# A change to a kernel

A Trainium2 kernel in Tile. Each change is traced through the code before it is run; then its result is given, and at the end why.

## The inputs

The reference program's inputs, by name, type and shape:

~~~text
x: float32 [32, 256, 320]
ctx_2048: float32 [32, 77, 512]
L0_xattn_to_q_w: float32 [320, 320]
L0_xattn_to_k_w: float32 [512, 320]
L0_xattn_to_v_w: float32 [512, 320]
L0_xattn_to_k_object_w: float32 [512, 320]
L0_xattn_to_v_object_w: float32 [512, 320]
L0_xattn_to_k_others_w: float32 [512, 320]
L0_xattn_to_v_others_w: float32 [512, 320]
L0_xattn_to_k_ip_w: float32 [512, 320]
L0_xattn_to_v_ip_w: float32 [512, 320]
L0_xattn_to_out_w: float32 [320, 320]
L0_xattn_to_out_b: float32 [320]
L1_xattn_Wq: float32 [320, 320]
L1_xattn_Wk: float32 [320, 512]
L1_xattn_Wv: float32 [320, 512]
L1_xattn_Wk_ip: float32 [320, 512]
L1_xattn_Wv_ip: float32 [320, 512]
L1_xattn_Wo: float32 [320, 320]
L1_xattn_bo: float32 [320]
~~~

## The kernel

This version passes the check below.

~~~python
from contextlib import ExitStack
import numpy as np
import concourse.bacc as bacc
import concourse.bass as bass
import concourse.tile as tile
from concourse import mybir
from concourse._compat import with_exitstack
from concourse.bass_utils import run_bass_kernel_spmd
from concourse.masks import make_identity
F32 = mybir.dt.float32
AF = mybir.ActivationFunctionType
ALU = mybir.AluOpType
AX = mybir.AxisListType
B, S, C, CA, L = 32, 256, 320, 512, 77
HEADS, HD = 20, 16
P = 128
NB = 2
NT = NB * S
NX = 2 * NT + S
NP = B // NB
NG = 5
NKA = CA // P
SCALE = 1.0 / HD**0.5
AHEAD = 4
def units_in_order():
    order = [(p, 0) for p in range(AHEAD)]
    for p in range(NP):
        order.append((p, 1))
        if p + AHEAD < NP:
            order.append((p + AHEAD, 0))
    return order
@with_exitstack
def xattn_kernel(ctx: ExitStack, tc: tile.TileContext, xT, cT, weights, biases, outT):
    nc = tc.nc
    const = ctx.enter_context(tc.tile_pool(name="const", bufs=1))
    io = ctx.enter_context(tc.tile_pool(name="io", bufs=3))
    work = ctx.enter_context(tc.tile_pool(name="work", bufs=3))
    probs = ctx.enter_context(tc.tile_pool(name="probs", bufs=4))
    ps_s = ctx.enter_context(tc.tile_pool(name="ps_s", bufs=3, space=bass.MemoryType.PSUM))
    ps_x = ctx.enter_context(tc.tile_pool(name="ps_x", bufs=2, space=bass.MemoryType.PSUM))
    units = units_in_order()
    NU = len(units)
    xs, cs = {}, {}
    def load_x(p):
        x_sb = io.tile([P, NX], F32, tag="x", name=f"x_{p}", bufs=AHEAD + 4)
        nc.sync.dma_start(out=x_sb, in_=xT[p])
        xs[p] = x_sb
    def load_context(u):
        p = units[u][0]
        c_sb = cs[u] = io.tile([P, NKA, NB * L], F32, tag="c", name=f"c_{u}", bufs=3)
        nc.sync.dma_start(out=c_sb, in_=cT[:, p])
    w_sb = []
    def load_weights(layer):
        wq, wk, wv, wo = weights[layer]
        d = {}
        for name, src in (("k", wk), ("q", wq), ("v", wv), ("o", wo)):
            if name in "kv":
                d[name] = const.tile([P, NKA, C], F32, name=f"w{name}_{layer}")
                nc.sync.dma_start(out=d[name], in_=src.rearrange("(t p) n -> p t n", p=P))
                continue
            d[name] = const.tile([P, 2, C], F32, name=f"w{name}_{layer}")
            nc.sync.dma_start(out=d[name], in_=src[0 : 2 * P].rearrange("(t p) n -> p t n", p=P))
            part = d[name + "2"] = const.tile([P, NB, 2 * P], F32, name=f"w{name}2_{layer}")
            both = d[name + "22"] = const.tile([P, P], F32, name=f"w{name}22_{layer}")
            nc.gpsimd.memset(part, 0.0)
            nc.gpsimd.memset(both, 0.0)
            for b in range(NB):
                r = slice(64 * b, 64 * b + 64)
                nc.sync.dma_start(out=part[r, b, :], in_=src[2 * P : C, 0 : 2 * P])
                nc.sync.dma_start(out=both[r, r], in_=src[2 * P : C, 2 * P : C])
        bias = d["b"] = const.tile([P, 3], F32, name=f"b_{layer}")
        src = biases[layer]
        nc.sync.dma_start(
            out=bias[:, 0:2], in_=src[0 : 2 * P].rearrange("(t p) n -> p (t n)", p=P)
        )
        for b in range(NB):
            nc.sync.dma_start(out=bias[64 * b : 64 * b + 64, 2:3], in_=src[2 * P : C])
        w_sb.append(d)
    load_context(0)
    load_weights(0)
    for p in range(AHEAD):
        load_x(p)
    load_weights(1)
    ident = const.tile([P, P], F32, name="ident")
    make_identity(nc, ident)
    vpads, maxes = [], []
    for i in range(3):
        v = const.tile([P, NB, HEADS // 2, 2, 2, HD], F32, name=f"vpad_{i}")
        nc.gpsimd.memset(v, 1.0)
        vpads.append(v)
    for i in range(2):
        m = const.tile([P, NB, 2, P], F32, name=f"max_{i}")
        nc.gpsimd.memset(m, 0.0)
        maxes.append(m)
    ctx.enter_context(tc.manual_schedule())
    r32 = const.tile([P, 32], F32, name="r32")
    nc.vector.tensor_reduce(r32, ident.rearrange("p (j c) -> p c j", c=32), AX.X, ALU.add)
    masks = const.tile([P, 2], F32, name="masks")
    nc.vector.tensor_reduce(masks, r32.rearrange("p (e d) -> p e d", d=HD), AX.X, ALU.add)
    less = const.tile([P, 2], F32, name="less")
    for e in range(2):
        i = HD * (1 - e)
        nc.vector.tensor_scalar_mul(less[:, e : e + 1], r32[:, i : i + 1], -1.0)
    st = [{} for _ in units]
    def cols(t):
        return slice(t * NT, (t + 1) * NT) if t < 2 else slice(2 * NT, NX)
    def of_group(x, g):
        if g < 4:
            return x[:, (g // 2) * NT + (g % 2) * S : (g // 2) * NT + (g % 2 + 1) * S]
        return x[:, 2 * NT : NX]
    def project(ps, w, w2, w22, x, t):
        if t < 2:
            m = slice(t * P, (t + 1) * P)
            nc.tensor.matmul(ps, w[:, 0, m], x[:, 0:NT], start=True, stop=False)
            for b in range(NB):
                nc.tensor.matmul(
                    ps[:, b * S : (b + 1) * S], w2[:, b, m], x[:, 2 * NT : NX], start=False, stop=False
                )
            nc.tensor.matmul(ps, w[:, 1, m], x[:, NT : 2 * NT], start=False, stop=True)
            return
        for kc in range(2):
            for b in range(NB):
                nc.tensor.matmul(
                    ps[64 * b : 64 * b + 64, 0:S],
                    w[:, kc, 2 * P : C],
                    x[:, kc * NT + b * S : kc * NT + (b + 1) * S],
                    start=(kc == 0),
                    stop=False,
                )
        nc.tensor.matmul(ps[:, 0:S], w22, x[:, 2 * NT : NX], start=False, stop=True)
    def keys(u):
        p, layer = units[u]
        w, c_sb = w_sb[layer], cs[u]
        kT = st[u]["k"] = work.tile([P, 2, NG, L], F32, tag="kT", name=f"kT_{u}", bufs=3)
        ps = ps_x.tile([P, 512], F32, tag="x", name=f"psk_{u}")
        for t in range(2):
            for kc in range(NKA):
                nc.tensor.matmul(
                    ps[:, t * 2 * L : (t + 1) * 2 * L],
                    w["k"][:, kc, t * P : (t + 1) * P],
                    c_sb[:, kc, :],
                    start=(kc == 0),
                    stop=(kc == NKA - 1),
                )
        for kc in range(NKA):
            for b in range(NB):
                nc.tensor.matmul(
                    ps[64 * b : 64 * b + 64, 4 * L : 5 * L],
                    w["k"][:, kc, 2 * P : C],
                    c_sb[:, kc, b * L : (b + 1) * L],
                    start=(kc == 0),
                    stop=(kc == NKA - 1),
                )
        src = ps[:, 0 : NG * L].rearrange("p (g k) -> p g k", k=L)
        for e in range(2):
            nc.vector.tensor_scalar_mul(kT[:, e], src, masks[:, e : e + 1])
        kM = st[u]["km"] = work.tile([P, 2, NG, L], F32, tag="kM", name=f"kM_{u}", bufs=3)
        for e in range(2):
            nc.gpsimd.tensor_scalar_add(kM[:, e], kT[:, e], less[:, e : e + 1])
    def queries(u, t):
        p, layer = units[u]
        w = w_sb[layer]
        if t == 0:
            st[u]["q"] = [
                work.tile([P, NX], F32, tag=f"q{e}", name=f"q{e}_{u}", bufs=3) for e in range(2)
            ]
        ps = ps_x.tile([P, 512], F32, tag="x", name=f"psq_{u}_{t}")
        project(ps, w["q"], w["q2"], w["q22"], xs[p], t)
        n = NT if t < 2 else S
        q0, q1 = st[u]["q"]
        nc.scalar.copy(q0[:, cols(t)], ps[:, 0:n])
        if t == 2:
            nc.sync.dma_start(out=q1, in_=q0)
    def vals(u, b):
        p, layer = units[u]
        w, c_sb = w_sb[layer], cs[u]
        vpad = st[u]["v"] = vpads[u % 3]
        ps = ps_x.tile([P, 512], F32, tag="x", name=f"psv_{u}_{b}")
        for kc in range(NKA):
            nc.tensor.matmul(
                ps[:L, :C],
                c_sb[:, kc, b * L : (b + 1) * L],
                w["v"][:, kc, :],
                start=(kc == 0),
                stop=(kc == NKA - 1),
            )
        nc.scalar.copy(
            vpad[:L, b].rearrange("p r e a d -> p r (e a) d")[:, :, 0:4:3, :],
            ps[:L, :C].rearrange("p (r e d) -> p r e d", e=2, d=HD),
        )
    def maxima(u, g):
        q0, kT, mx = st[u]["q"][0], st[u]["k"], maxes[u % 2]
        t, b = (g // 2, g % 2) if g < 4 else (2, 0)
        q = of_group(q0, g)
        ps = [ps_s.tile([P, 2, 512], F32, tag="s", name=f"psm_{u}_{g}_{h}") for h in range(2)]
        for c in range(S // P):
            for j in range(4):
                r = slice(32 * j, 32 * j + 32)
                nc.tensor.matmul(
                    ps[j // 2][:, j % 2, c * 2 * L : (c + 1) * 2 * L],
                    q[r, c * P : (c + 1) * P],
                    kT[r, :, g, :],
                    start=True,
                    stop=True,
                )
        for h in range(2):
            nc.vector.tensor_reduce(
                mx[:, b].rearrange("p c (j i) -> p j c i", i=32)[
                    :, 2 * h : 2 * h + 2, :, 2 * t : 2 * t + 2
                ],
                ps[h][:, :, : 4 * L].rearrange("p j (c e k) -> p j c e k", e=2, k=L),
                AX.X,
                ALU.max,
            )
    def turn(u):
        mx = maxes[u % 2]
        ps = ps_x.tile([P, 512], F32, tag="x", name=f"pst_{u}")
        for b in range(NB):
            for c in range(S // P):
                i = (2 * b + c) * P
                nc.tensor.transpose(ps[:, i : i + P], mx[:, b, c, :], ident)
        mT = work.tile([P, NB, S], F32, tag="mT", name=f"mT_{u}", bufs=2)
        nc.scalar.copy(mT.rearrange("p b n -> p (b n)"), ps)
        rows = mT.rearrange("(j i) b n -> i j b n", i=32)
        for e in range(2):
            q = st[u]["q"][e].rearrange("(j i) n -> i j n", i=32)[HD * (1 - e)]
            for t in range(2):
                nc.sync.dma_start(out=q[:, cols(t)], in_=rows[2 * t + e].rearrange("j b n -> j (b n)"))
            nc.sync.dma_start(out=q[:, cols(2)], in_=rows[4 + e, :, 0])
    def scores(u, g):
        kM = st[u]["km"]
        ps = [ps_s.tile([P, 2, 512], F32, tag="s", name=f"pss_{u}_{g}_{h}") for h in range(2)]
        for e in range(2):
            q = of_group(st[u]["q"][e], g)
            for j in range(4):
                r = slice(32 * j, 32 * j + 32)
                nc.tensor.matmul(
                    ps[j // 2][:L, j % 2, e * S : (e + 1) * S], kM[r, e, g, :], q[r, :],
                    start=True, stop=True,
                )
        for h in range(2):
            pT = probs.tile([P, 2, 512], F32, tag="pT", name=f"pT_{u}_{g}_{h}")
            nc.scalar.activation(pT[:L], ps[h][:L], AF.Exp, scale=SCALE)
            st[u]["p", g, h] = pT
    def values(u, g):
        vpad = st[u]["v"]
        if g == 0:
            st[u]["o"] = work.tile([P, NX], F32, tag="oT", name=f"oT_{u}", bufs=2)
        po = ps_x.tile([P, 2, S], F32, tag="x", name=f"po_{u}_{g}")
        pTs = [st[u].pop(("p", g, h)) for h in range(2)]
        for e in range(2):
            for j in range(4):
                if g < 4:
                    b, pair = g % 2, 4 * (g // 2) + j
                else:
                    b, pair = j // 2, 8 + j % 2
                nc.tensor.matmul(
                    po[32 * j : 32 * j + 32, e, :],
                    vpad[:L, b, pair, e].rearrange("p a d -> p (a d)"),
                    pTs[j // 2][:L, j % 2, e * S : (e + 1) * S],
                    start=True,
                    stop=True,
                )
        turned = work.tile([P, 2 * (S + HD)], F32, tag="turned", name=f"turned_{u}_{g}", bufs=2)
        nc.vector.transpose(turned[:, 0 : 2 * S], po.rearrange("p e n -> p (e n)"))
        sums = turned[:, HD : 2 * S - HD].rearrange("p (e n) -> p e n", e=2)[:, :, 0 : S - HD : 32]
        inv = work.tile([P, 2, S // 32], F32, tag="inv", name=f"inv_{u}_{g}", bufs=2)
        nc.vector.reciprocal(inv, sums)
        outs = turned.rearrange("p (e n) -> p e n", e=2)[:, :, 0:S]
        outs = outs.rearrange("p e (q r) -> p e q r", r=32)[:, :, :, 0:HD]
        normal = work.tile([P, S // 32, 2, HD], F32, tag="normal", name=f"normal_{u}_{g}", bufs=2)
        nc.vector.tensor_tensor(
            normal.rearrange("p q e d -> p e q d"),
            outs,
            inv.unsqueeze(3).broadcast_to([P, 2, S // 32, HD]),
            ALU.mult,
        )
        nc.vector.transpose(of_group(st[u]["o"], g), normal.rearrange("p q e d -> p (q e d)"))
    def finish(u, t):
        p, layer = units[u]
        w, x_sb, oT = w_sb[layer], xs[p], st[u]["o"]
        ps = ps_x.tile([P, 512], F32, tag="x", name=f"psy_{u}_{t}")
        project(ps, w["o"], w["o2"], w["o22"], oT, t)
        n = NT if t < 2 else S
        nc.vector.scalar_tensor_tensor(
            x_sb[:, cols(t)], ps[:, 0:n], w["b"][:, t : t + 1], x_sb[:, cols(t)], ALU.add, ALU.add
        )
        if t < 2:
            return
        if layer == 1:
            nc.sync.dma_start(out=outT[p], in_=x_sb)
        st[u].clear()
    place = {}
    def at(slot, where, step):
        place.setdefault((slot, where), []).append(step)
    for u, (p, layer) in enumerate(units):
        s = NG * u
        if layer == 0 and p >= AHEAD:
            at(s - 17, "load", lambda p=p: load_x(p))
        if u > 0:
            at(s - 14, "load", lambda u=u: load_context(u))
        at(s - 10, "late", lambda u=u: keys(u))
        for t in range(3):
            at(s - 9 + t, "early", lambda u=u, t=t: queries(u, t))
        for b in range(NB):
            at(s - 6 + b, "early", lambda u=u, b=b: vals(u, b))
        for g in range(NG):
            at(s - 7 + g, "maxima", lambda u=u, g=g: maxima(u, g))
            at(s + g, "scores", lambda u=u, g=g: scores(u, g))
            at(s + g + 1, "values", lambda u=u, g=g: values(u, g))
        at(s - 2, "late", lambda u=u: turn(u))
        for t in range(3):
            at(s + NG + 1 + t, "late", lambda u=u, t=t: finish(u, t))
    order = ("load", "scores", "early", "maxima", "values", "late")
    for slot in range(min(s for s, _ in place), max(s for s, _ in place) + 1):
        for where in order:
            for step in place.get((slot, where), ()):
                step()
def to_columns(x):
    a = x.reshape(NP, NB, S, C).transpose(0, 3, 1, 2)
    main = a[:, : 2 * P].reshape(NP, 2, P, NT).transpose(0, 2, 1, 3).reshape(NP, P, 2 * NT)
    rest = a[:, 2 * P :].transpose(0, 2, 1, 3).reshape(NP, P, S)
    return np.concatenate([main, rest], axis=2)
def from_columns(y):
    main = y[:, :, : 2 * NT].reshape(NP, P, 2, NT).transpose(0, 2, 1, 3).reshape(NP, 2 * P, NB, S)
    rest = y[:, :, 2 * NT :].reshape(NP, NB, C - 2 * P, S).transpose(0, 2, 1, 3)
    a = np.concatenate([main, rest], axis=1)
    return np.ascontiguousarray(a.transpose(0, 2, 3, 1)).reshape(B, S, C)
def kernel(
    x,
    ctx_2048,
    L0_xattn_to_q_w,
    L0_xattn_to_k_w,
    L0_xattn_to_v_w,
    L0_xattn_to_k_object_w,
    L0_xattn_to_v_object_w,
    L0_xattn_to_k_others_w,
    L0_xattn_to_v_others_w,
    L0_xattn_to_k_ip_w,
    L0_xattn_to_v_ip_w,
    L0_xattn_to_out_w,
    L0_xattn_to_out_b,
    L1_xattn_Wq,
    L1_xattn_Wk,
    L1_xattn_Wv,
    L1_xattn_Wk_ip,
    L1_xattn_Wv_ip,
    L1_xattn_Wo,
    L1_xattn_bo,
):
    x, ctx = np.asarray(x), np.asarray(ctx_2048)
    arrays = {
        "xT": to_columns(x),
        "cT": ctx.reshape(NP, NB * L, NKA, P).transpose(3, 0, 2, 1),
        "wq0": np.asarray(L0_xattn_to_q_w),
        "wk0": np.asarray(L0_xattn_to_k_w),
        "wv0": np.asarray(L0_xattn_to_v_w),
        "wo0": np.asarray(L0_xattn_to_out_w),
        "b0": np.asarray(L0_xattn_to_out_b).reshape(C, 1),
        "wq1": np.asarray(L1_xattn_Wq).T,
        "wk1": np.asarray(L1_xattn_Wk).T,
        "wv1": np.asarray(L1_xattn_Wv).T,
        "wo1": np.asarray(L1_xattn_Wo).T,
        "b1": np.asarray(L1_xattn_bo).reshape(C, 1),
    }
    arrays = {f"in_{k}_dram": np.ascontiguousarray(v) for k, v in arrays.items()}
    nc = bacc.Bacc("TRN2", target_bir_lowering=False, num_devices=1)
    t = {
        k[3:-5]: nc.dram_tensor(k, v.shape, mybir.dt.from_np(v.dtype), kind="ExternalInput").ap()
        for k, v in arrays.items()
    }
    outT = nc.dram_tensor("out_0_dram", (NP, P, NX), F32, kind="ExternalOutput").ap()
    with tile.TileContext(nc) as tc:
        xattn_kernel(
            tc,
            t["xT"],
            t["cT"],
            [[t[f"w{n}{i}"] for n in "qkvo"] for i in range(2)],
            [t["b0"], t["b1"]],
            outT,
        )
    r = run_bass_kernel_spmd(nc, [arrays], core_ids=[0])
    return from_columns(r.results[0]["out_0_dram"])
~~~

## The check

Each version is built for the chip and then run in the instruction-level simulator with its race detector on. The run must end, and the outputs must be finite and agree with the reference within bounds. A version can fail by a data race, a semaphore race, a deadlock, NaN or inf, wrong values, a read of memory that it has not written, or a refusal by the build. The simulator fills memory that was never written with NaN and refuses most reads of bytes that still belong to an earlier tile. Tile gives a tile its slot at its first write; tiles of one tag take their slots in the order in which the code first writes them, while other ready work may be reordered; a deadlock over slots is found when the kernel is built. The race detector takes semaphore waits and drains, with what follows from them, as order. Queue order serves between TensorE's matmuls and transposes, except in the row-tile case below; on another engine it does not order a compute instruction's write after an earlier compute instruction's read, whatever the distance. It also counts as data races, when nothing orders them, two engines on one PSUM bank and 32-partition quadrant, reads included; two matmuls from different row tiles of one tiling mode into one bank and quadrant; and two Pool instructions in which different Q7 cores both read or both write the same 16 partitions, the cores being counted from each operand's start partition. A wait on an engine's compute instruction covers its earlier compute instructions. Most reads of SBUF or PSUM bytes last written under another tensor's name are refused, padding included.

## Change 1, to the kernel above

~~~diff
--- before.py
+++ after.py
@@ -35,11 +35,12 @@
     const = ctx.enter_context(tc.tile_pool(name="const", bufs=1))
     io = ctx.enter_context(tc.tile_pool(name="io", bufs=3))
     work = ctx.enter_context(tc.tile_pool(name="work", bufs=3))
-    probs = ctx.enter_context(tc.tile_pool(name="probs", bufs=4))
-    ps_s = ctx.enter_context(tc.tile_pool(name="ps_s", bufs=3, space=bass.MemoryType.PSUM))
-    ps_x = ctx.enter_context(tc.tile_pool(name="ps_x", bufs=2, space=bass.MemoryType.PSUM))
+    probs = ctx.enter_context(tc.tile_pool(name="probs", bufs=8))
+    psum = ctx.enter_context(tc.tile_pool(name="psum", bufs=8, space=bass.MemoryType.PSUM))
     units = units_in_order()
     NU = len(units)
+    def bank(name):
+        return psum.tile([P, 512], F32, tag="bank", name=name)
     xs, cs = {}, {}
     def load_x(p):
         x_sb = io.tile([P, NX], F32, tag="x", name=f"x_{p}", bufs=AHEAD + 4)
@@ -60,13 +61,12 @@
                 continue
             d[name] = const.tile([P, 2, C], F32, name=f"w{name}_{layer}")
             nc.sync.dma_start(out=d[name], in_=src[0 : 2 * P].rearrange("(t p) n -> p t n", p=P))
-            part = d[name + "2"] = const.tile([P, NB, 2 * P], F32, name=f"w{name}2_{layer}")
+            part = d[name + "2"] = const.tile([P, 2 * P], F32, name=f"w{name}2_{layer}")
             both = d[name + "22"] = const.tile([P, P], F32, name=f"w{name}22_{layer}")
-            nc.gpsimd.memset(part, 0.0)
             nc.gpsimd.memset(both, 0.0)
             for b in range(NB):
                 r = slice(64 * b, 64 * b + 64)
-                nc.sync.dma_start(out=part[r, b, :], in_=src[2 * P : C, 0 : 2 * P])
+                nc.sync.dma_start(out=part[r, :], in_=src[2 * P : C, 0 : 2 * P])
                 nc.sync.dma_start(out=both[r, r], in_=src[2 * P : C, 2 * P : C])
         bias = d["b"] = const.tile([P, 3], F32, name=f"b_{layer}")
         src = biases[layer]
@@ -108,16 +108,24 @@
         if g < 4:
             return x[:, (g // 2) * NT + (g % 2) * S : (g // 2) * NT + (g % 2 + 1) * S]
         return x[:, 2 * NT : NX]
-    def project(ps, w, w2, w22, x, t):
-        if t < 2:
-            m = slice(t * P, (t + 1) * P)
-            nc.tensor.matmul(ps, w[:, 0, m], x[:, 0:NT], start=True, stop=False)
-            for b in range(NB):
-                nc.tensor.matmul(
-                    ps[:, b * S : (b + 1) * S], w2[:, b, m], x[:, 2 * NT : NX], start=False, stop=False
-                )
-            nc.tensor.matmul(ps, w[:, 1, m], x[:, NT : 2 * NT], start=False, stop=True)
-            return
+    def project(ps, w, w2, x):
+        for b0, start in ((0, True), (1, False)):
+            for t in range(2):
+                b = (b0 + t) % 2
+                nc.tensor.matmul(
+                    ps[t][:, b * S : (b + 1) * S],
+                    w2[64 * b : 64 * b + 64, t * P : (t + 1) * P],
+                    x[64 * b : 64 * b + 64, 2 * NT : NX],
+                    start=start,
+                    stop=False,
+                )
+        for t in range(2):
+            for kc in range(2):
+                nc.tensor.matmul(
+                    ps[t], w[:, kc, t * P : (t + 1) * P], x[:, kc * NT : (kc + 1) * NT],
+                    start=False, stop=(kc == 1),
+                )
+    def project_rest(ps, w, w22, x):
         for kc in range(2):
             for b in range(NB):
                 nc.tensor.matmul(
@@ -132,7 +140,7 @@
         p, layer = units[u]
         w, c_sb = w_sb[layer], cs[u]
         kT = st[u]["k"] = work.tile([P, 2, NG, L], F32, tag="kT", name=f"kT_{u}", bufs=3)
-        ps = ps_x.tile([P, 512], F32, tag="x", name=f"psk_{u}")
+        ps = bank(f"psk_{u}")
         for t in range(2):
             for kc in range(NKA):
                 nc.tensor.matmul(
@@ -157,25 +165,29 @@
         kM = st[u]["km"] = work.tile([P, 2, NG, L], F32, tag="kM", name=f"kM_{u}", bufs=3)
         for e in range(2):
             nc.gpsimd.tensor_scalar_add(kM[:, e], kT[:, e], less[:, e : e + 1])
-    def queries(u, t):
+    def queries(u):
         p, layer = units[u]
         w = w_sb[layer]
-        if t == 0:
-            st[u]["q"] = [
-                work.tile([P, NX], F32, tag=f"q{e}", name=f"q{e}_{u}", bufs=3) for e in range(2)
-            ]
-        ps = ps_x.tile([P, 512], F32, tag="x", name=f"psq_{u}_{t}")
-        project(ps, w["q"], w["q2"], w["q22"], xs[p], t)
-        n = NT if t < 2 else S
+        q0, _ = st[u]["q"] = [
+            work.tile([P, NX], F32, tag=f"q{e}", name=f"q{e}_{u}", bufs=3) for e in range(2)
+        ]
+        ps = [bank(f"psq_{u}_{t}") for t in range(2)]
+        project(ps, w["q"], w["q2"], xs[p])
+        for t in range(2):
+            nc.scalar.copy(q0[:, cols(t)], ps[t])
+    def queries_rest(u):
+        p, layer = units[u]
+        w = w_sb[layer]
         q0, q1 = st[u]["q"]
-        nc.scalar.copy(q0[:, cols(t)], ps[:, 0:n])
-        if t == 2:
-            nc.sync.dma_start(out=q1, in_=q0)
+        ps = bank(f"psq_{u}_2")
+        project_rest(ps, w["q"], w["q22"], xs[p])
+        nc.scalar.copy(q0[:, cols(2)], ps[:, 0:S])
+        nc.sync.dma_start(out=q1, in_=q0)
     def vals(u, b):
         p, layer = units[u]
         w, c_sb = w_sb[layer], cs[u]
         vpad = st[u]["v"] = vpads[u % 3]
-        ps = ps_x.tile([P, 512], F32, tag="x", name=f"psv_{u}_{b}")
+        ps = bank(f"psv_{u}_{b}")
         for kc in range(NKA):
             nc.tensor.matmul(
                 ps[:L, :C],
@@ -192,29 +204,28 @@
         q0, kT, mx = st[u]["q"][0], st[u]["k"], maxes[u % 2]
         t, b = (g // 2, g % 2) if g < 4 else (2, 0)
         q = of_group(q0, g)
-        ps = [ps_s.tile([P, 2, 512], F32, tag="s", name=f"psm_{u}_{g}_{h}") for h in range(2)]
+        ps = [bank(f"psm_{u}_{g}_{j}") for j in range(4)]
         for c in range(S // P):
             for j in range(4):
                 r = slice(32 * j, 32 * j + 32)
                 nc.tensor.matmul(
-                    ps[j // 2][:, j % 2, c * 2 * L : (c + 1) * 2 * L],
+                    ps[j][:, c * 2 * L : (c + 1) * 2 * L],
                     q[r, c * P : (c + 1) * P],
                     kT[r, :, g, :],
                     start=True,
                     stop=True,
                 )
-        for h in range(2):
+        for j in range(4):
+            i = 32 * j + 2 * t
             nc.vector.tensor_reduce(
-                mx[:, b].rearrange("p c (j i) -> p j c i", i=32)[
-                    :, 2 * h : 2 * h + 2, :, 2 * t : 2 * t + 2
-                ],
-                ps[h][:, :, : 4 * L].rearrange("p j (c e k) -> p j c e k", e=2, k=L),
+                mx[:, b, :, i : i + 2],
+                ps[j][:, : 4 * L].rearrange("p (c e k) -> p c e k", e=2, k=L),
                 AX.X,
                 ALU.max,
             )
     def turn(u):
         mx = maxes[u % 2]
-        ps = ps_x.tile([P, 512], F32, tag="x", name=f"pst_{u}")
+        ps = bank(f"pst_{u}")
         for b in range(NB):
             for c in range(S // P):
                 i = (2 * b + c) * P
@@ -229,25 +240,24 @@
             nc.sync.dma_start(out=q[:, cols(2)], in_=rows[4 + e, :, 0])
     def scores(u, g):
         kM = st[u]["km"]
-        ps = [ps_s.tile([P, 2, 512], F32, tag="s", name=f"pss_{u}_{g}_{h}") for h in range(2)]
+        ps = [bank(f"pss_{u}_{g}_{j}") for j in range(4)]
         for e in range(2):
             q = of_group(st[u]["q"][e], g)
             for j in range(4):
                 r = slice(32 * j, 32 * j + 32)
                 nc.tensor.matmul(
-                    ps[j // 2][:L, j % 2, e * S : (e + 1) * S], kM[r, e, g, :], q[r, :],
+                    ps[j][:L, e * S : (e + 1) * S], kM[r, e, g, :], q[r, :],
                     start=True, stop=True,
                 )
-        for h in range(2):
-            pT = probs.tile([P, 2, 512], F32, tag="pT", name=f"pT_{u}_{g}_{h}")
-            nc.scalar.activation(pT[:L], ps[h][:L], AF.Exp, scale=SCALE)
-            st[u]["p", g, h] = pT
+        st[u]["p", g] = [probs.tile([P, 512], F32, tag="pT", name=f"pT_{u}_{g}_{j}") for j in range(4)]
+        for j in range(4):
+            nc.scalar.activation(st[u]["p", g][j][:L], ps[j][:L], AF.Exp, scale=SCALE)
     def values(u, g):
         vpad = st[u]["v"]
         if g == 0:
             st[u]["o"] = work.tile([P, NX], F32, tag="oT", name=f"oT_{u}", bufs=2)
-        po = ps_x.tile([P, 2, S], F32, tag="x", name=f"po_{u}_{g}")
-        pTs = [st[u].pop(("p", g, h)) for h in range(2)]
+        po = bank(f"po_{u}_{g}")
+        pT = st[u].pop(("p", g))
         for e in range(2):
             for j in range(4):
                 if g < 4:
@@ -255,14 +265,14 @@
                 else:
                     b, pair = j // 2, 8 + j % 2
                 nc.tensor.matmul(
-                    po[32 * j : 32 * j + 32, e, :],
+                    po[32 * j : 32 * j + 32, e * S : (e + 1) * S],
                     vpad[:L, b, pair, e].rearrange("p a d -> p (a d)"),
-                    pTs[j // 2][:L, j % 2, e * S : (e + 1) * S],
+                    pT[j][:L, e * S : (e + 1) * S],
                     start=True,
                     stop=True,
                 )
         turned = work.tile([P, 2 * (S + HD)], F32, tag="turned", name=f"turned_{u}_{g}", bufs=2)
-        nc.vector.transpose(turned[:, 0 : 2 * S], po.rearrange("p e n -> p (e n)"))
+        nc.vector.transpose(turned[:, 0 : 2 * S], po)
         sums = turned[:, HD : 2 * S - HD].rearrange("p (e n) -> p e n", e=2)[:, :, 0 : S - HD : 32]
         inv = work.tile([P, 2, S // 32], F32, tag="inv", name=f"inv_{u}_{g}", bufs=2)
         nc.vector.reciprocal(inv, sums)
@@ -276,42 +286,51 @@
             ALU.mult,
         )
         nc.vector.transpose(of_group(st[u]["o"], g), normal.rearrange("p q e d -> p (q e d)"))
-    def finish(u, t):
-        p, layer = units[u]
-        w, x_sb, oT = w_sb[layer], xs[p], st[u]["o"]
-        ps = ps_x.tile([P, 512], F32, tag="x", name=f"psy_{u}_{t}")
-        project(ps, w["o"], w["o2"], w["o22"], oT, t)
+    def add(u, t, ps):
+        p, layer = units[u]
+        x = xs[p][:, cols(t)]
         n = NT if t < 2 else S
         nc.vector.scalar_tensor_tensor(
-            x_sb[:, cols(t)], ps[:, 0:n], w["b"][:, t : t + 1], x_sb[:, cols(t)], ALU.add, ALU.add
+            x, ps[:, 0:n], w_sb[layer]["b"][:, t : t + 1], x, ALU.add, ALU.add
         )
-        if t < 2:
-            return
+    def finish(u):
+        w = w_sb[units[u][1]]
+        ps = [bank(f"psy_{u}_{t}") for t in range(2)]
+        project(ps, w["o"], w["o2"], st[u]["o"])
+        for t in range(2):
+            add(u, t, ps[t])
+    def finish_rest(u):
+        p, layer = units[u]
+        w = w_sb[layer]
+        ps = bank(f"psy_{u}_2")
+        project_rest(ps, w["o"], w["o22"], st[u]["o"])
+        add(u, 2, ps)
         if layer == 1:
-            nc.sync.dma_start(out=outT[p], in_=x_sb)
+            nc.sync.dma_start(out=outT[p], in_=xs[p])
         st[u].clear()
     place = {}
     def at(slot, where, step):
         place.setdefault((slot, where), []).append(step)
     for u, (p, layer) in enumerate(units):
         s = NG * u
+        last = u == NU - 1
         if layer == 0 and p >= AHEAD:
-            at(s - 17, "load", lambda p=p: load_x(p))
+            at(s - 14, "load", lambda p=p: load_x(p))
         if u > 0:
-            at(s - 14, "load", lambda u=u: load_context(u))
-        at(s - 10, "late", lambda u=u: keys(u))
-        for t in range(3):
-            at(s - 9 + t, "early", lambda u=u, t=t: queries(u, t))
-        for b in range(NB):
-            at(s - 6 + b, "early", lambda u=u, b=b: vals(u, b))
+            at(s - 12, "load", lambda u=u: load_context(u))
+        at(s - 8, "full", lambda u=u: queries(u))
+        at(s - 7, "full", lambda u=u: keys(u))
+        at(s - 6, "full", lambda u=u: vals(u, 0))
+        at(s - 5, "full", lambda u=u: vals(u, 1))
+        at(s - 5, "full", lambda u=u: queries_rest(u))
         for g in range(NG):
-            at(s - 7 + g, "maxima", lambda u=u, g=g: maxima(u, g))
+            at(s - 6 + g, "maxima", lambda u=u, g=g: maxima(u, g))
             at(s + g, "scores", lambda u=u, g=g: scores(u, g))
             at(s + g + 1, "values", lambda u=u, g=g: values(u, g))
-        at(s - 2, "late", lambda u=u: turn(u))
-        for t in range(3):
-            at(s + NG + 1 + t, "late", lambda u=u, t=t: finish(u, t))
-    order = ("load", "scores", "early", "maxima", "values", "late")
+        at(s - 2, "full", lambda u=u: turn(u))
+        at(s + NG + 1, "full", lambda u=u: finish(u))
+        at(s + NG + (1 if last else 4), "full", lambda u=u: finish_rest(u))
+    order = ("load", "maxima", "scores", "values", "full")
     for slot in range(min(s for s, _ in place), max(s for s, _ in place) + 1):
         for where in order:
             for step in place.get((slot, where), ()):
~~~

### Trace

1. Hunks in order.
- Pools: `probs` goes to 8 slots; `ps_s` and `ps_x` become one pool `psum`, tag "bank", 8 slots of [128, 512] fp32.
- `part` becomes [128, 256]; its memset goes; both halves are loaded by DMA.
- `project` writes two banks with 64-row operands; `project_rest` keeps the old t = 2 code.
- `keys`, `vals`, `turn`: `bank(...)`.
- `queries` is split into `queries` and `queries_rest`.
- `maxima`, `scores`: four banks each, four reduces or activations.
- `values`: flat `po`, four `pT` tiles.
- `finish` is split into `add`, `finish`, `finish_rest`.
- New slots and the order `("load", "maxima", "scores", "values", "full")`.

2. Space. Eight banks of 2 KiB fill PSUM exactly. `probs` holds 8 × 2 KiB, as 4 × 4 KiB before; `part` shrinks. Nothing grows.

3. Is `part` read unwritten? `part[r, :]` is loaded for rows 0:64 and 64:128, all 256 columns. The read `w2[64 * b : 64 * b + 64, t * P : (t + 1) * P]` lies inside that. For this read the removed memset is not needed.

4. `project`, first loop by hand:
- A: b0=0, t=0, b=0: rows 0:64, `ps[0][:, 0:256]`, start.
- B: b0=0, t=1, b=1: rows 64:128, `ps[1][:, 256:512]`, start.
- C: b0=1, t=0, b=1: rows 64:128, `ps[0][:, 256:512]`.
- D: b0=1, t=1, b=0: rows 0:64, `ps[1][:, 0:256]`.

Values: A and B clear the bits of their whole banks on four quadrants, C and D find clear bits and overwrite, and the four full matmuls then add on all 512 columns. Both operands start on the same partition, 0 or 64. The sums are right if the writes do not collide.

5. Do they collide? The Trainium skill, "TensorE: Matmul & The Clock Gate", says that the operands' start partition picks the row tile and that matmuls in distinct row groups run concurrently. A is row tile 0 and C is row tile 64, both of size 64 × 128; both write the bank of `ps[0]`, partitions 0:128, so all four quadrants. B (tile 64) and D (tile 0) do the same on `ps[1]`. The Trainium skill, "PSUM — Partial Sum Buffer", states that different row tiles may not access one bank together, that software must synchronise them, and that disjoint columns do not help.

6. What could order A before C? B stands between them and shares C's row tile, but no wait hangs on B: it writes another bank and its inputs `w2` and `x` are those of A. A to C is queue order alone, which the check does not accept across row tiles. It accepts semaphore waits and drains, and the code has neither between these four instructions. Tile gives two TensorE instructions queue order only and expects each row tile to have a PSUM tile of its own; `maxima` and `scores` keep that with `ps[j]` per `r`, and the old `project` avoided it with the zero-padded 128-row `w2[:, b, m]`. The pair A, C meets the detector's definition of a data race on every schedule.

7. When is it met? Unit 0 has s = 0. `load_context(1)` stands at slot −7, `load_x(4)` much later, so the first placed step is `queries(0)` at slot −8. A and C are the first and third matmuls of the kernel. Only a build refusal can come earlier.

8. Slot deadlock on "bank"? Within one slot the code allocates 4 (`maxima`), 4 (`scores`), 1 (`values`), then up to 2 per full step. Each step writes its banks and traces their readers in the same step, and no step needs more than 4 of 8 together. A new tile waits for readers that stand earlier in the code. No cycle forms.

9. SBUF tags, slots relative to the unit.
- `pT`: group g is written at s+g and read at s+g+1, where `scores` of g+1 comes first: 8 live, 8 slots. Group g+2 is written after `values(g)`.
- `q0`: written s−8, last read s+4; unit u+3 writes at s+7.
- `q1`: written s−5; u+3 at s+10.
- `kT`, `kM`: written s−7, last read s−2 and s+4; u+3 at s+8.
- `c`: loaded s−12, last read s−5; u+3 at s+3.
- `oT`, 2 slots: written s+1, last read by `finish_rest` at s+9; u+2 writes at s+11.
- `vpads`: last read s+5, rewritten at s+9.
- `maxes`: read at s−2, rewritten from s+4.
- `x`, 8 slots: `units` runs (0..3,0), (0,1), (4,0), (1,1), (5,0)…; (p,0) for p ≥ 4 is unit 2p−3, and (p,1) is unit 2p+4 for p ≤ 12. `x_8` loads at 5·13−14 = 51; `x_0` is stored at 5·4+9 = 29. `x_15` loads at 121; `x_7` is stored at 99.

Every tag frees its slot in time.

10. Code order of producers and readers. `maxima(u,0)` at s−6 follows `queries` (s−8) and `keys` (s−7). `maxima(u,4)` at s−2 reads columns 1024:1280, written by `queries_rest` at s−5. `turn` at s−2 is "full", after `maxima` of that slot and after the `q1` copy. Layer 1 after layer 0: (0,0) ends at slot 9, (0,1) starts at 20−8 = 12. (3,0) ends at 24, (3,1) is unit 10. The tail: (15,0) is unit 27 and ends at 144; (12,1)..(15,1) are units 28..31, and unit 31 starts at 147. (14,0) is unit 25, ends at 134; unit 30 starts at 142. The last unit runs `finish` then `finish_rest` in slot s+6, after `values(u,4)` at s+5. All reads find finished data.

11. Index rewrites. `mx[:, b, :, i : i + 2]` with `i = 32 * j + 2 * t` is shape [128, 2, 2], the old (j, c, i) positions; the input is [128, 2, 2, 77] over 308 written columns. The four matmuls of `maxima` with `start=True` accumulate nothing. The activation into `pT[j][:L]` reads 77 × 512, written by e = 0 and 1. `po[32 * j : 32 * j + 32, e * S : (e + 1) * S]` covers all 128 × 512 before the transpose; these are column tiles on one row tile. `add` has one PSUM input and operands from partition 0. The arithmetic is unchanged.

12. Bank reuse across steps. A new tile's first write waits for the release of the old tile, which follows its reader on VectorE or ScalarE, and that reader waited on the matmuls. Row tiles of different steps are ordered through that chain. Each bank has one reading engine.

13. Weighing. No space, operand, slot or value fault turned up. The one fault is steps 5 to 7: row tiles 0 and 64 write one bank and quadrant with only queue order between them, in the first `queries(0)`. The small doubts are whether the builder refuses this pattern first or adds a wait, which the printed lines do not show. The forecast is a data race on PSUM.

Verdict before the run: it fails with a data race (chance of passing: 14 in 100).

### Result

The version failed with a data race.

~~~text
PsumBankConflict: PSUM bank conflict (core 0): PE WRITE(psq_0_0_158) and the earlier PE WRITE(psq_0_0_158) both use PSUM bank 0, partitions 0-31, and nothing orders them: the earlier instruction is PE instruction #1 and engine PE is only synchronized with PE instructions through #0. PSUM collision: two Tensor Engine matmuls from different row tiles (stationary operands at SBUF partitions 0 and 64, tiling mode 64x128) write the same PSUM bank quadrant (partitions 0-127 and 0-127) without ordering. The PE array runs different row tiles of one tiling mode concurrently; on trn2 this is NRT error 1004 (PSUM_COLLISION) at 4 or more fp32 columns per matmul and silently wrong sums at 1-2 columns.
Prior Instruction I-160 :  PE Matmult wait:S[DMAHW0_49]>=48 out=[dt.float32@psq_0_0_158_set:[[512, 128], [1, 256]]] in=[dt.float32@x_0_98_set+1024:[[1280, 64], [1, 256]], dt.float32@wq2_0_76_set:[[256, 64], [1, 128]]] start_tensor_calc=True stop_tensor_calc=False tile_size=(64, 128) tile_position=(0, 0) 
Current Instruction I-162 :  PE Matmult out=[dt.float32@psq_0_0_158_set+256:[[512, 128], [1, 256]]] in=[dt.float32@x_0_98_set+82944:[[1280, 64], [1, 256]], dt.float32@wq2_0_76_set+16384:[[256, 64], [1, 128]]] start_tensor_calc=False stop_tensor_calc=False tile_size=(64, 128) tile_position=(64, 0) 
~~~

## Trying a fix

Steps 4 to 6 found this fault. The message's I-160 is A and I-162 is C: tile positions (0, 0) and (64, 0), tiling mode 64x128, both in `psq_0_0`. A repair must give each PSUM bank a single 64-row tile, so the bank should follow `b`, not `t`.

~~~diff
--- before.py
+++ after.py
@@ -110,20 +110,23 @@
         return x[:, 2 * NT : NX]
     def project(ps, w, w2, x):
-        for b0, start in ((0, True), (1, False)):
-            for t in range(2):
-                b = (b0 + t) % 2
-                nc.tensor.matmul(
-                    ps[t][:, b * S : (b + 1) * S],
+        for t in range(2):
+            for b in range(NB):
+                nc.tensor.matmul(
+                    ps[b][:, t * S : (t + 1) * S],
                     w2[64 * b : 64 * b + 64, t * P : (t + 1) * P],
                     x[64 * b : 64 * b + 64, 2 * NT : NX],
-                    start=start,
+                    start=(t == 0),
                     stop=False,
                 )
         for t in range(2):
             for kc in range(2):
-                nc.tensor.matmul(
-                    ps[t], w[:, kc, t * P : (t + 1) * P], x[:, kc * NT : (kc + 1) * NT],
-                    start=False, stop=(kc == 1),
-                )
+                for b in range(NB):
+                    nc.tensor.matmul(
+                        ps[b][:, t * S : (t + 1) * S],
+                        w[:, kc, t * P : (t + 1) * P],
+                        x[:, kc * NT + b * S : kc * NT + (b + 1) * S],
+                        start=False,
+                        stop=(kc == 1),
+                    )
     def project_rest(ps, w, w22, x):
         for kc in range(2):
@@ -172,8 +175,9 @@
             work.tile([P, NX], F32, tag=f"q{e}", name=f"q{e}_{u}", bufs=3) for e in range(2)
         ]
-        ps = [bank(f"psq_{u}_{t}") for t in range(2)]
+        ps = [bank(f"psq_{u}_{b}") for b in range(NB)]
         project(ps, w["q"], w["q2"], xs[p])
-        for t in range(2):
-            nc.scalar.copy(q0[:, cols(t)], ps[t])
+        q = q0[:, 0 : 2 * NT].rearrange("p (t b n) -> p b t n", b=NB, n=S)
+        for b in range(NB):
+            nc.scalar.copy(q[:, b], ps[b].rearrange("p (t n) -> p t n", n=S))
     def queries_rest(u):
         p, layer = units[u]
@@ -287,17 +291,18 @@
         )
         nc.vector.transpose(of_group(st[u]["o"], g), normal.rearrange("p q e d -> p (q e d)"))
-    def add(u, t, ps):
-        p, layer = units[u]
-        x = xs[p][:, cols(t)]
-        n = NT if t < 2 else S
+    def add(u, t, where, ps):
+        p, layer = units[u]
+        x = xs[p][:, where]
         nc.vector.scalar_tensor_tensor(
-            x, ps[:, 0:n], w_sb[layer]["b"][:, t : t + 1], x, ALU.add, ALU.add
+            x, ps, w_sb[layer]["b"][:, t : t + 1], x, ALU.add, ALU.add
         )
     def finish(u):
         w = w_sb[units[u][1]]
-        ps = [bank(f"psy_{u}_{t}") for t in range(2)]
+        ps = [bank(f"psy_{u}_{b}") for b in range(NB)]
         project(ps, w["o"], w["o2"], st[u]["o"])
-        for t in range(2):
-            add(u, t, ps[t])
+        for b in range(NB):
+            for t in range(2):
+                i = t * NT + b * S
+                add(u, t, slice(i, i + S), ps[b][:, t * S : (t + 1) * S])
     def finish_rest(u):
         p, layer = units[u]
@@ -305,5 +310,5 @@
         ps = bank(f"psy_{u}_2")
         project_rest(ps, w["o"], w["o22"], st[u]["o"])
-        add(u, 2, ps)
+        add(u, 2, cols(2), ps[:, 0:S])
         if layer == 1:
             nc.sync.dma_start(out=outT[p], in_=xs[p])
~~~

Bank `b` now takes 64-row matmuls from row tile 64·b alone. `start` at `t == 0` clears its bits once, so the `t == 1` half overwrites and the full matmuls add. Two banks per call remain, and the readers regroup columns as t·NT + b·S. The risks are the detector's view of 64-row against full 128-row matmuls in one bank, the strided copy, and a fault the first stop hid. A pass is likely. Chance of passing: 83 in 100.

The patched version stopped with an error in the simulator.

~~~text
RuntimeError: I-168: start=False matmul into psq_0_0_158 outside an open accumulation group in that PSUM bank (none started, already stopped, or the data belongs to another group): missing start=True?
~~~

### A second try, on top of the first

The first stop is gone; the first try's cause held but its patch fell short. The refused I-168 writes `psq_0_0` with `start=False`. If A is still I-160, as the first message had it, the four 64-row matmuls are I-160 to I-163 and the full ones begin at I-164. With `b` innermost, I-166 is t = 0, kc = 1, b = 0 and carries `stop=True`; I-168 is t = 1, kc = 0, b = 0, in the same bank. The patched line `stop=(kc == 1)` thus ended bank 0's group at its first half, while I-162 had been accepted on columns outside those of the start, so the group likely covers the bank. With the matmuls in this order, a repair can keep one group open from each bank's only start to its last matmul. In this order a second start would clear the bits under finished 64-row sums, so here the stop is moved instead. `finish` shares `project` and is mended with it.

~~~diff
--- before.py
+++ after.py
@@ -127,5 +127,5 @@
                         x[:, kc * NT + b * S : kc * NT + (b + 1) * S],
                         start=False,
-                        stop=(kc == 1),
+                        stop=(t == 1 and kc == 1),
                     )
     def project_rest(ps, w, w22, x):
~~~

Each bank now has one start, at its t = 0 matmul of 64 rows, and one stop, at t = 1, kc = 1, its last of six matmuls. No `start=False` matmul follows a stop. All readers stand after `project` in the code. The remaining risks are a simulator that wants a stop on the first half's own columns, and a later race that both stops hid. The banks, sums and columns do not change, so a pass is likely. Chance of passing: 83 in 100.

The patched version passed the check.

The run confirms the single stop per bank and, with the stop before it, the grouping of banks by `b`; nothing ran on a chip. The patch cures the fault. It gives up the four full matmuls of 512 columns for eight of 256, and `finish` makes four adds of 256 columns instead of two of 512. "A repair must give each PSUM bank a single 64-row tile" is too strong: a semaphore wait or a drain between the row tiles would also order them, and the zero-padded 128-row operand of the old `project` keeps one row tile. Both callers of `project` are mended.

## Why change 1 failed

The deciding rule comes from the message and from the Trainium skill, "PSUM — Partial Sum Buffer", which agree: different row tiles of one tiling mode may not write one bank and quadrant together, and software must order them. The old `project` was protected by the zero-padded 128-row `w2[:, b, m]`, which kept a single row tile.

The second stop has its own rule, in the simulator: after a `stop=True`, a `start=False` matmul like these into the same bank and quadrants is refused until a new start opens an accumulation group, so here the flag belongs on the bank's last matmul. The same page says that `last_mm` has no observable effect on the hardware, so this was no second fault of a chip.

Whether a chip would be harmed by the failing version is open: the page reports error 1004 from 4 fp32 columns per matmul upward, and these matmuls write 256, but B, on C's row tile, stands between A and C (not run on a chip).

The trace in hindsight. The forecast of a data race was right, and steps 5 to 7 decided it. One count is false: step 11 speaks of four matmuls in `maxima`, but the loops over `c` and `j` issue eight, two into each bank; its conclusion stands, since all carry `start=True` and no two write the same columns. Step 6 is inexact where it calls the inputs of B those of A: the tiles are the same, but B reads rows 64:128, and that half of `w2` has a DMA of its own. A wait for that DMA would not order A before C, so the conclusion stands. The result settles the doubt in step 13: the builder accepted the pattern and ordered nothing between A and C. Steps 6, 8 and 12 rested on Tile's behaviour, which the printed lines do not contain. The pair B, D on `ps[1]` from step 5 was not reported, as the run stopped at A and C; the patched version removes it with the same banks per `b`. Steps 8 to 10 gain support from the patched version, which leaves the schedule, the pools and the count of banks alone and passes.

To carry over. When a change replaces a full 128-row matmul by matmuls on partition slices such as `64 * b : 64 * b + 64`, unroll the loop and list row tile against PSUM bank. Two row tiles of one tiling mode that write one bank and quadrant need separate banks or quadrants, operands on one row tile, or a semaphore wait or drain between them, even with disjoint columns or another matmul between them. When the banks are regrouped, recount which matmul is first and which is last in each, and place `start` and `stop` there.
